# Depth of the ring of split value tiles that feeds the closing accumulation matmuls of a two-layer CIN kernel

A Trainium2 kernel in raw Bass, reviewed for correctness before it was run.

## The reference

~~~python
import numpy as np
import jax
import jax.numpy as jnp
def _softmax(x, axis=-1):
    return jax.nn.softmax(x, axis=axis)
def _gelu(x):
    return jax.nn.gelu(x, approximate=True)
def _silu(x):
    return jax.nn.silu(x)
def _sigmoid(x):
    return jax.nn.sigmoid(x)
def _layernorm(x, axis=-1, eps=1e-05):
    m = jnp.mean(x, axis=axis, keepdims=True)
    v = jnp.var(x, axis=axis, keepdims=True)
    return (x - m) / jnp.sqrt(v + eps)
def _scatter_add(tgt, idx, src, axis=0):
    return tgt.at[idx].add(src)
def _segment_sum(src, seg, n):
    return jax.ops.segment_sum(src, seg, n)
kernel_name = 'mk_rec_standalone_d1_rec_r8_721921'
def setup_inputs(seed: int=0):
    np.random.seed(seed)
    _w = jnp.asarray
    def _rec_inputs():
        import jax
        import jax.numpy as jnp
        _rk = jax.random.key(seed)
        r_inputs = -0.000886322 + 1.00077 * jax.random.normal(jax.random.fold_in(_rk, 1), (512, 26, 32), jnp.float32)
        return r_inputs
    r_inputs = _rec_inputs()
    def _L0_rec_setup():
        import jax, jax.numpy as jnp
        import numpy as np
        M_FIELDS = 26
        H1 = 128
        H2 = 128
        BATCH = 256
        EMB_K = 32
        def _cin_layer(x_prev, x0, W, b):
            return jnp.einsum('bik,bjk,hij->bhk', x_prev, x0, W) + b[None, :, None]
        key = jax.random.key(seed)
        k0, k1, k2, k3, k4 = jax.random.split(key, 5)
        inputs = jax.random.normal(k0, (BATCH, M_FIELDS, EMB_K), dtype=jnp.float32)
        W1 = jax.random.normal(k1, (H1, M_FIELDS, M_FIELDS), dtype=jnp.float32) * 0.05
        b1 = jax.random.normal(k2, (H1,), dtype=jnp.float32) * 0.05
        W2 = jax.random.normal(k3, (H2, H1, M_FIELDS), dtype=jnp.float32) * 0.05
        b2 = jax.random.normal(k4, (H2,), dtype=jnp.float32) * 0.05
        return {'inputs': inputs, 'W1': W1, 'b1': b1, 'W2': W2, 'b2': b2}
    _L0_rec_all = _L0_rec_setup()
    _L0_rec_in = {k: v for k, v in _L0_rec_all.items() if k in ('W1', 'b1', 'W2', 'b2')}
    del _L0_rec_all
    return {'r_inputs': r_inputs, 'L0_rec_W1': _L0_rec_in['W1'], 'L0_rec_b1': _L0_rec_in['b1'], 'L0_rec_W2': _L0_rec_in['W2'], 'L0_rec_b2': _L0_rec_in['b2']}
def reference(r_inputs, L0_rec_W1, L0_rec_b1, L0_rec_W2, L0_rec_b2):
    import jax
    import jax.numpy as jnp
    def _L0_rec_ref(inputs, W1, b1, W2, b2):
        import jax, jax.numpy as jnp
        import numpy as np
        M_FIELDS = 26
        H1 = 128
        H2 = 128
        BATCH = 256
        EMB_K = 32
        def _cin_layer(x_prev, x0, W, b):
            return jnp.einsum('bik,bjk,hij->bhk', x_prev, x0, W) + b[None, :, None]
        x1 = _cin_layer(inputs, inputs, W1, b1)
        x2 = _cin_layer(x1, inputs, W2, b2)
        res = jnp.concatenate([x1, x2], axis=1)
        return jnp.sum(res, axis=-1)
    y = _L0_rec_ref(r_inputs, L0_rec_W1, L0_rec_b1, L0_rec_W2, L0_rec_b2)
    return y
_drawn_inputs = setup_inputs
def setup_inputs(seed=0):
    import zlib
    import numpy as np
    out = dict(_drawn_inputs(seed))
    spreads = {}
    factors = {}
    for name, (base, spread) in spreads.items():
        noise = np.random.default_rng([zlib.crc32(name.encode()), seed]).standard_normal(out[name].shape)
        drawn = base * np.exp(spread * noise) if base else spread * noise
        out[name] = jnp.asarray(drawn.astype(out[name].dtype))
    for name, factor in factors.items():
        out[name] = (out[name] * factor).astype(out[name].dtype)
    return out
~~~

## The kernel before

This version passed the check below.

~~~python
from contextlib import ExitStack
import numpy as np
import concourse.bass as bass
from concourse import mybir
F32 = mybir.dt.float32
F32R = mybir.dt.float32r
ACT = mybir.ActivationFunctionType
ALU = mybir.AluOpType
BATCH, M, K = 512, 26, 32
H = 128
MC = M + 1
BL = 128 // K
GROUPS = BATCH // BL
GB = 16
BLOCKS = GROUPS // GB
HALF = M // 2
def tri(n):
    return n * (n + 1) // 2
FIELD_PAIRS = tri(HALF)
SIZES = [FIELD_PAIRS, FIELD_PAIRS + 1 + HALF]
CC = FIELD_PAIRS
COLS = [0, SIZES[0]]
PAIRS = sum(SIZES)
CROSS = HALF * HALF
W_SIZES = [FIELD_PAIRS, FIELD_PAIRS + 1]
W_COLS = [0, FIELD_PAIRS + CROSS]
WEIGHTS = sum(W_SIZES) + CROSS
W_ROWS = -(-WEIGHTS // 128)
PART = 4
W2_LOADS = [(0, M // PART // 2 * PART), (M // PART // 2 * PART, M)]
W2_PARTS = [(j, min(j + PART, M)) for j in range(0, M, PART)]
PLACE = [128 - FIELD_PAIRS, 128]
INNER_ORDER = [[[12, 9], [11, 10], [8, 6], [7, 0], [5, 4], [3, 2, 1]],
               [[12, 7, 0], [11, 8, 1], [10, 9, 2], [6, 5, 4, 3]]]
def inner_starts(n):
    starts, ends, at = {}, [], 0
    for ks in INNER_ORDER[n]:
        for k in ks:
            starts[k] = at
            at += tri(k + 1)
        while len(ends) * PLACE[n] < at:
            ends.append(min((len(ends) + 1) * PLACE[n], at))
        at = len(ends) * PLACE[n]
    return starts, ends
def common_pieces(starts, cuts):
    return [(max(a0, b0), min(a1, b1), i, t)
            for i, (a0, a1) in enumerate(zip(starts, starts[1:]))
            for t, (b0, b1) in enumerate(zip(cuts, cuts[1:])) if max(a0, b0) < min(a1, b1)]
INNER_AT, INNER_ROWS, INNER_MOVES = [], [], []
for half in range(2):
    starts, ends = inner_starts(half)
    assert sorted(starts) == list(range(HALF))
    INNER_AT.append(starts)
    INNER_ROWS.append([end - place * PLACE[half] for place, end in enumerate(ends)])
    INNER_MOVES.append(sorted(
        ((max(at, t * PLACE[half]) - at, min(at + tri(k + 1), (t + 1) * PLACE[half]) - at, k, t,
          max(at, t * PLACE[half]) - t * PLACE[half])
         for k, at in starts.items() for t in range(len(ends))
         if max(at, t * PLACE[half]) < min(at + tri(k + 1), (t + 1) * PLACE[half])), key=lambda m: m[3:]))
HIGH_TILES = len(INNER_ROWS[1])
LOW_ROWS = [FIELD_PAIRS + rows for rows in INNER_ROWS[0]]
INNER_SUMS = [len(rows) * place for rows, place in zip(INNER_ROWS, PLACE)]
SECOND_ROW = [SIZES[0], SIZES[1], 0]
SECOND_CUTS = [0, 128 - SIZES[0], (256 - PAIRS) // HALF * HALF, CROSS]
SECOND_MOVES = common_pieces([HALF * a for a in range(HALF + 1)], SECOND_CUTS)
SECOND_ROWS = [row + c1 - c0 for row, c0, c1 in zip(SECOND_ROW, SECOND_CUTS, SECOND_CUTS[1:])]
assert len(LOW_ROWS) == HALF and max(SECOND_ROWS) <= 128
BANK = 512
BANKS = 8
WIDTH = BL * MC
PER_BANK = BANK // WIDTH
FILLS = 2 * GB // PER_BANK
C_PER_BANK = BANK // H
SLOTS = [HALF, HALF + 1]
LOW_FILLS = [(s, min(s + C_PER_BANK, HALF)) for s in range(0, HALF, C_PER_BANK)]
C_FILLS = LOW_FILLS + [(HALF, HALF + 1)]
D_FILL = FILLS
BLOCK1_FILL = D_FILL + M
C_FILL = BLOCK1_FILL + FILLS
REST_FILL = C_FILL + len(C_FILLS) - 2 * FILLS
SUM_BANKS = [REST_FILL % BANKS, (REST_FILL + 1) % BANKS]
EVACUATED_D = D_FILL + 2 * M
BLOCK1_EVACUATED = BLOCK1_FILL + M
C_EVACUATED = C_FILL + M
REST_EVACUATED = REST_FILL + M
INNER_FILL = REST_FILL + FILLS * BLOCKS + 2
SPLIT = HALF + HIGH_TILES
SPLIT_ROWS = LOW_ROWS + INNER_ROWS[1]
SPLIT_GROUPS = LOW_FILLS + [(HALF, SPLIT)]
FIRST_VALUES = 4
X1_PLACE = 3
X1_KEPT = 10
HIGH_TURN = 8
RING = 3
LOW_TURN = 2
assert len(W2_PARTS) < FILLS
assert GB % PER_BANK == 0 and FILLS % BANKS == 0 and max(SIZES) <= 128 and HIGH_TILES <= C_PER_BANK
INNER_EVACUATED = REST_EVACUATED + FILLS * BLOCKS
HIGH_EVACUATED = INNER_EVACUATED - FILLS // 2
def build(nc, x_cols, w_pairs, w1_t, w2_t, b2, eye, factors, out_t):
    with ExitStack() as ctx:
        def sb(name, shape, dtype=F32):
            return ctx.enter_context(nc.sbuf_tensor(name, shape, dtype))
        def sem(name):
            return ctx.enter_context(nc.semaphore(name))
        x_dense = sb("x_dense", [128, GROUPS, MC])
        x_diag = sb("x_diag", [128, 2, BL, GB, MC])
        moments = sb("moments", [128, 2 * MC, BATCH])
        w_hi = sb("w_hi", [128, W_ROWS, 128], F32R)
        w_lo = sb("w_lo", [128, W_ROWS, 128], F32R)
        u_t = sb("u_t", [128, 3, H])
        ident = sb("ident", [128, H])
        b2_raw = sb("b2_raw", [128, 1])
        b2_k = sb("b2_k", [128, 1])
        warm = sb("warm", [128, 1])
        factor = sb("factor", [128, HALF + 1 + HIGH_TILES])
        d_own = [sb(f"d_own{n}", [128, HALF, W_SIZES[n]]) for n in range(2)]
        with (nc.sbuf_tensor("w2_hi", [128, M, H], F32R) as w2_hi,
              nc.sbuf_tensor("w2_lo", [128, M, H], F32R) as w2_lo):
            pass
        low_sum = sb("low_sum", [128, HALF, 128])
        coef = sb("coef", [128, sum(SLOTS) + HIGH_TILES, H])
        res = sb("res", [128, 2, BATCH])
        with (nc.sbuf_tensor("value_hi", [128, RING, BATCH], F32R) as value_hi,
              nc.sbuf_tensor("value_lo", [128, RING, BATCH], F32R) as value_lo,
              nc.sbuf_tensor("coef_hi", [128, SPLIT, H], F32R) as coef_hi,
              nc.sbuf_tensor("coef_lo", [128, SPLIT, H], F32R) as coef_lo):
            pass
        prods = [sb(f"prods{slot}", [128, GB, PAIRS]) for slot in range(2)]
        ps = ctx.enter_context(nc.psum_tensor("ps", [128, BANKS, BANK], F32))
        early = 2 * GB * BL
        raw = moments[:, :, early:early + H]
        w2_raw = raw[:, 0:M, :]
        w_raw = raw[:, M:M + 2 * W_ROWS, :]
        w_sum = w_raw[:, 0:W_ROWS, :]
        u_t_raw = raw[:, M + 2 * W_ROWS:M + 2 * W_ROWS + 6, :]
        late = BATCH // 2
        d_cross = moments[:, 0:M, late:late + CROSS].rearrange("p j (a b) -> p j a b", b=HALF)
        d_other = [moments[:, M + HALF * (1 - n):M + HALF * (2 - n),
                           late + SIZES[1]:late + SIZES[1] + W_SIZES[n]]
                   for n in range(2)]
        high_sum = moments[:, M + HALF:M + HALF + SLOTS[1], late:late + SIZES[1]]
        second = x_diag[:, 0].rearrange("p a g m -> p (a g m)")[:, 0:BATCH]
        inner_sums = res[:, :, :].rearrange("p a b -> p (a b)")[:, 0:sum(INNER_SUMS)]
        inner_sum = [inner_sums[:, 0:INNER_SUMS[0]], inner_sums[:, INNER_SUMS[0]:]]
        NG = HIGH_TILES * BATCH
        x_flat = x_dense[:, :, :].rearrange("p g m -> p (g m)")
        gathered = x_flat[:, 0:NG].rearrange("p (t b) -> p t b", b=BATCH)
        def split_values(u, rows):
            return moments[0:rows, HALF + u, :] if u < HALF else gathered[0:rows, u - HALF, :]
        def split_coefs(u0, u1):
            first = u0 if u0 < HALF else u0 + SLOTS[1]
            return coef[:, first:first + u1 - u0, :]
        w_loaded = sem("w_loaded")
        w2_loaded = [sem("w2_loaded0"), sem("w2_loaded1")]
        w2_hi_ready = sem("w2_hi_ready")
        w2_lo_ready = sem("w2_lo_ready")
        small_loaded = sem("small_loaded")
        x_first = sem("x_first")
        x_second = sem("x_second")
        x_rest = sem("x_rest")
        diag_zeroed = sem("diag_zeroed")
        diag_copied = sem("diag_copied")
        diag_loaded = [sem("diag_loaded0"), sem("diag_loaded1")]
        w_split = sem("w_split")
        u_ready = sem("u_ready")
        constant_zeroed = sem("constant_zeroed")
        cross_part = sem("cross_part")
        own_kept = sem("own_kept")
        inner_zeroed = sem("inner_zeroed")
        inner_part = [sem("inner_part0"), sem("inner_part1")]
        inner_ready = [sem("inner_ready0"), sem("inner_ready1")]
        low_ready = sem("low_ready")
        gathered_low = [sem(f"gathered_low{m}") for m in range(len(LOW_FILLS))]
        gathered_high = sem("gathered_high")
        ones_set = sem("ones_set")
        high_summed = sem("high_summed")
        low_summed = sem("low_summed")
        high_prods0 = sem("high_prods0")
        low_prods0 = sem("low_prods0")
        prods_ready = sem("prods_ready")
        weights_filled = sem("weights_filled")
        filled = sem("filled")
        evacuated = sem("evacuated")
        cross_ready = sem("cross_ready")
        coef_hi_ready = sem("coef_hi_ready")
        coef_lo_ready = sem("coef_lo_ready")
        value_hi_ready = sem("value_hi_ready")
        value_lo_ready = sem("value_lo_ready")
        value_used = sem("value_used")
        first_sum = sem("first_sum")
        b2_ready = sem("b2_ready")
        res_ready = sem("res_ready")
        stored = sem("stored")
        def bank(n):
            return ps[:, n % BANKS, :]
        def half_products(eng, t, slot, n, g0=0, g1=GB):
            x = x_dense[:, bass.ds(t * GB + g0, g1 - g0), :]
            lo = n * HALF
            out = prods[slot][:, g0:g1, COLS[n]:COLS[n] + SIZES[n]]
            for b in range(HALF):
                last = eng.tensor_tensor(
                    out[:, :, tri(b):tri(b + 1)], x[:, :, lo:lo + b + 1],
                    x[:, :, lo + b:lo + b + 1].to_broadcast([128, g1 - g0, b + 1]), ALU.mult)
            if n:
                last = eng.tensor_tensor(
                    out[:, :, CC + 1:], x[:, :, HALF:M],
                    x[:, :, M:MC].to_broadcast([128, g1 - g0, HALF]), ALU.mult)
            return last
        def inner_coefs(eng, queue, n):
            d = d_own[n]
            for k in range(HALF):
                for j in range(k + 1):
                    at = INNER_AT[n][k] + tri(j)
                    last = eng.tensor_tensor(inner_sum[n][:, at:at + j + 1], d[:, j, tri(k):tri(k) + j + 1],
                                             d[:, 0:j + 1, tri(k) + j], ALU.add)
            last.then_inc(inner_part[n], 1)
            queue.wait_ge(inner_part[n], 1)
            for k in range(HALF):
                part = inner_sum[n][:, INNER_AT[n][k]:INNER_AT[n][k] + tri(k + 1)]
                last = eng.tensor_tensor(part, part, d[:, k, 0:tri(k + 1)], ALU.add)
            last.then_inc(inner_ready[n], 1)
        block = ctx.enter_context(nc.Block())
        @block.sync
        def _(sp):
            def load_diag(t, slot):
                for bl in range(BL):
                    rows = slice(K * bl, K * (bl + 1))
                    sp.dma_start(x_diag[rows, slot, bl].rearrange("p g m -> p (g m)"),
                                 x_cols[rows, bass.ds(t * (GB * MC), GB * MC)]).then_inc(diag_loaded[slot], 16)
            sp.dma_start(x_flat[:, 0:GB * MC], x_cols[:, 0:GB * MC]).then_inc(x_first, 16)
            sp.dma_start(w_raw, w_pairs.rearrange("p (r c) -> p r c", c=128)).then_inc(w_loaded, 16)
            sp.dma_start(x_flat[:, GB * MC:2 * GB * MC], x_cols[:, GB * MC:2 * GB * MC]).then_inc(x_second, 16)
            for part, (j0, j1) in enumerate(W2_LOADS):
                sp.dma_start(w2_raw[:, j0:j1, :], w2_t[:, j0 * H:j1 * H].rearrange("p (r c) -> p r c", c=H)
                             ).then_inc(w2_loaded[part], 16)
            sp.dma_start(u_t_raw, w1_t.rearrange("p (r c) -> p r c", c=H)).then_inc(small_loaded, 16)
            sp.dma_start(ident[:, :], eye).then_inc(small_loaded, 16)
            sp.dma_start(b2_raw[:, :], b2).then_inc(small_loaded, 16)
            sp.dma_start(factor[:, :], factors).then_inc(small_loaded, 16)
            sp.wait_ge(diag_zeroed, 2)
            load_diag(1, 1)
            sp.dma_start(x_flat[:, 2 * GB * MC:], x_cols[:, 2 * GB * MC:]).then_inc(x_rest, 16)
            with sp.Fori(1, BLOCKS // 2) as i:
                for slot in range(2):
                    sp.wait_ge(filled, i * (2 * FILLS) + (slot - 1) * FILLS)
                    load_diag(2 * i + slot, slot)
            def gather_high(moves):
                for r0, r1, k, t, row in moves:
                    sp.dma_start(gathered[row:row + r1 - r0, t, :], moments[r0:r1, MC + HALF + k, :]
                                 ).then_inc(gathered_high, 16)
            sp.wait_ge(prods_ready, 2 * (BLOCKS - 1))
            sp.wait_ge(evacuated, HIGH_EVACUATED)
            gather_high([move for move in INNER_MOVES[1] if move[3] == 0])
            sp.wait_ge(evacuated, INNER_EVACUATED)
            for r0, r1, k, t, row in INNER_MOVES[0]:
                row += FIELD_PAIRS
                sp.dma_start(moments[row:row + r1 - r0, HALF + t, :], moments[r0:r1, k, :]
                             ).then_inc(gathered_low[t // C_PER_BANK], 16)
            gather_high([move for move in INNER_MOVES[1] if move[3] > 0])
            for n in range(2):
                sp.wait_ge(res_ready, n + 1)
                sp.dma_start(out_t[n], res[:, n, :]).then_inc(stored, 16)
            sp.wait_ge(stored, 32)
        @block.gpsimd
        def _(pool):
            nc.gpsimd.memset(x_diag[:, 0], 0.0).then_inc(diag_zeroed, 1)
            pool.wait_ge(x_first, 16)
            half_products(nc.gpsimd, 0, 0, 0).then_inc(low_prods0, 1)
            for m, (j0, j1) in enumerate(W2_PARTS):
                pool.wait_ge(w2_hi_ready, m + 1)
                nc.gpsimd.tensor_tensor(w2_lo[:, j0:j1, :], w2_raw[:, j0:j1, :], w2_hi[:, j0:j1, :].bitcast(F32),
                                        ALU.subtract).then_inc(w2_lo_ready, 1)
            nc.gpsimd.memset(x_diag[:, 1], 0.0).then_inc(diag_zeroed, 1)
            nc.gpsimd.memset(high_sum[:, 0:HALF, CC:CC + 1], 0.0).then_inc(constant_zeroed, 1)
            nc.gpsimd.memset(high_sum[:, HALF, 0:CC + 1], 0.0).then_inc(constant_zeroed, 1)
            pool.wait_ge(own_kept, M)
            nc.gpsimd.memset(inner_sums, 0.0).then_inc(inner_zeroed, 1)
            pool.wait_ge(inner_zeroed, 1)
            inner_coefs(nc.gpsimd, pool, 0)
            pool.wait_ge(inner_ready[0], 1)
            pool.wait_ge(low_summed, 1)
            nc.gpsimd.tensor_copy(low_sum[:, :, FIELD_PAIRS:],
                                  inner_sum[0].rearrange("p (s r) -> p s r", r=PLACE[0])).then_inc(low_ready, 1)
            pool.wait_ge(evacuated, HIGH_EVACUATED)
            places = (moments[:, M, :], moments[:, MC + M, :], second)
            for r0, r1, a, t in SECOND_MOVES:
                row = SECOND_ROW[t] + r0 - SECOND_CUTS[t]
                b = CC + 1 + r0 - HALF * a
                pool.dma_start(places[t][row:row + r1 - r0, :],
                               moments[b:b + r1 - r0, MC + a, :]).then_inc(cross_ready, 16)
        @block.vector
        def _(dve):
            for p in prods:
                nc.vector.memset(p[:, :, COLS[1] + CC:COLS[1] + CC + 1], 1.0).then_inc(ones_set, 1)
            dve.wait_ge(x_first, 16)
            half_products(nc.vector, 0, 0, 1, 0, GB // 2).then_inc(high_prods0, 1)
            half_products(nc.vector, 0, 0, 1, GB // 2, GB).then_inc(high_prods0, 1)
            dve.wait_ge(w_loaded, 16)
            nc.vector.tensor_tensor(w_sum, w_sum, w_raw[:, W_ROWS:, :], ALU.add).then_inc(w_split, 1)
            dve.wait_ge(w_split, 1)
            nc.vector.tensor_copy(w_hi[:, :, :], w_sum).then_inc(w_split, 1)
            dve.wait_ge(w_split, 2)
            nc.vector.tensor_tensor(w_lo[:, :, :], w_sum, w_hi[:, :, :].bitcast(F32), ALU.subtract
                                    ).then_inc(w_split, 1)
            dve.wait_ge(x_second, 16)
            for n in (1, 0):
                half_products(nc.vector, 1, 1, n).then_inc(prods_ready, 1)
            dve.wait_ge(small_loaded, 64)
            nc.vector.tensor_tensor(u_t[:, :, :], u_t_raw[:, 0:3, :], u_t_raw[:, 3:6, :], ALU.add).then_inc(u_ready, 1)
            nc.vector.tensor_scalar(b2_k[:, :], b2_raw[:, :], float(K), None, ALU.mult).then_inc(b2_ready, 1)
            for j in range(M):
                n = j // HALF
                dve.wait_ge(evacuated, D_FILL + 2 * (j + 1))
                nc.vector.tensor_copy(
                    d_own[n][:, j % HALF, :],
                    bank(D_FILL + j)[:, W_COLS[n]:W_COLS[n] + W_SIZES[n]]).then_inc(own_kept, 1)
                if n:
                    c = j - HALF
                    nc.vector.tensor_tensor(low_sum[:, :, tri(c):tri(c + 1)],
                                            d_cross[:, c, 0:c + 1, :].rearrange("p a b -> p b a"),
                                            d_cross[:, 0:c + 1, c, :].rearrange("p a b -> p b a"), ALU.add)
                    last = nc.vector.tensor_tensor(high_sum[:, 0:HALF, tri(c):tri(c + 1)],
                                                   d_cross[:, HALF + c, :, 0:c + 1],
                                                   d_cross[:, HALF:HALF + c + 1, :, c].rearrange("p b a -> p a b"),
                                                   ALU.add)
            last.then_inc(cross_part, 1)
            dve.wait_ge(cross_part, 1)
            dve.wait_ge(constant_zeroed, 2)
            dve.wait_ge(own_kept, M)
            nc.vector.tensor_copy(high_sum[:, HALF, CC + 1:], d_own[1][:, :, CC]).then_inc(high_summed, 1)
            for n, sums, summed in ((1, high_sum, high_summed), (0, low_sum, low_summed)):
                part = sums[:, 0:HALF, 0:W_SIZES[n]]
                nc.vector.tensor_tensor(part, part, d_other[n], ALU.add).then_inc(summed, 1)
            dve.wait_ge(x_rest, 16)
            with dve.Fori(1, BLOCKS // 2) as i:
                for slot in range(2):
                    t = 2 * i + slot
                    for f, n in enumerate((1, 0)):
                        dve.wait_ge(filled, t * FILLS + ((f + 1) * (FILLS // 2) - 2 * FILLS))
                        half_products(nc.vector, t, slot, n).then_inc(prods_ready, 1)
            dve.wait_ge(inner_zeroed, 1)
            inner_coefs(nc.vector, dve, 1)
            def coefs_low(g, u0, u1):
                dve.wait_ge(coef_hi_ready, g + 1)
                nc.vector.tensor_tensor(coef_lo[:, u0:u1, :], split_coefs(u0, u1),
                                        coef_hi[:, u0:u1, :].bitcast(F32), ALU.subtract).then_inc(coef_lo_ready, 1)
            for g, (u0, u1) in enumerate(LOW_FILLS):
                coefs_low(g, u0, u1)
            for u in range(SPLIT):
                if u == FIRST_VALUES:
                    coefs_low(len(LOW_FILLS), HALF, SPLIT)
                rows = SPLIT_ROWS[u]
                dve.wait_ge(value_hi_ready, u + 1)
                nc.vector.tensor_tensor(value_lo[0:rows, u % RING, :], split_values(u, rows),
                                        value_hi[0:rows, u % RING, :].bitcast(F32), ALU.subtract
                                        ).then_inc(value_lo_ready, 1)
        @block.tensor
        def _(pe):
            def fill_banks(slot, fills, first_bank, left=None, before=None):
                for f in fills:
                    n = 1 - f // (FILLS // 2)
                    if left is not None:
                        pe.wait_ge(left, before + (f + 1 - BANKS))
                    for g in range(PER_BANK):
                        gg = f % (FILLS // 2) * PER_BANK + g
                        last = nc.tensor.matmul(
                            bank(first_bank + f)[0:SIZES[n], g * WIDTH:(g + 1) * WIDTH],
                            prods[slot][:, gg, COLS[n]:COLS[n] + SIZES[n]],
                            x_diag[:, slot, :, gg, :], start=True, stop=True)
                    last.then_inc(filled, 1)
            def block_moments(slot, first_bank, left, before, ready, diag_count):
                pe.wait_ge(diag_loaded[slot], diag_count)
                for n in range(2):
                    pe.wait_ge(prods_ready, ready + n)
                    fill_banks(slot, range(n * (FILLS // 2), (n + 1) * (FILLS // 2)), first_bank, left, before)
            pe.wait_ge(ones_set, 2)
            pe.wait_ge(diag_copied, BL)
            for part in range(2):
                pe.wait_ge(high_prods0, part + 1)
                fill_banks(0, range(part * (FILLS // 4), (part + 1) * (FILLS // 4)), 0)
            pe.wait_ge(low_prods0, 1)
            fill_banks(0, range(FILLS // 2, FILLS), 0)
            pe.wait_ge(w_split, 3)
            for j in range(M):
                n = D_FILL + j
                if j % PART == 0:
                    pe.wait_ge(w2_lo_ready, j // PART + 1)
                if j >= BANKS:
                    pe.wait_ge(own_kept, j - BANKS + 1)
                else:
                    pe.wait_ge(evacuated, n - BANKS + 1)
                out = bank(n)[:, 0:WEIGHTS]
                hi, lo = (w[:, :, :].rearrange("p r c -> p (r c)")[:, 0:WEIGHTS] for w in (w_hi, w_lo))
                nc.tensor.matmul(out, w2_hi[:, j, :], hi, start=True, stop=False)
                nc.tensor.matmul(out, w2_hi[:, j, :], lo, start=False, stop=False)
                nc.tensor.matmul(out, w2_lo[:, j, :], hi, start=False, stop=True).then_inc(weights_filled, 1)
            block_moments(1, BLOCK1_FILL, own_kept, M, 1, 16 * BL)
            def turn(fill, pieces):
                for i, piece in enumerate(pieces):
                    last = nc.tensor.transpose(bank(fill)[0:piece.shape[1], i * H:(i + 1) * H], piece,
                                               ident[:, :])
                last.then_inc(weights_filled, 1)
            pe.wait_ge(small_loaded, 64)
            pe.wait_ge(high_summed, 2)
            for m, (s0, s1) in enumerate(C_FILLS):
                pe.wait_ge(evacuated, C_EVACUATED + m - BANKS + 1)
                turn(C_FILL + m, [high_sum[:, s, 0:W_SIZES[1] if s < HALF else SIZES[1]] for s in range(s0, s1)])
            with pe.Fori(1, BLOCKS // 2) as i:
                for slot in range(2):
                    block_moments(slot, REST_FILL, evacuated, i * (2 * FILLS) + (REST_EVACUATED + FILLS * slot),
                                  i * 4 + (2 * slot - 1), (i + slot) * (16 * BL))
            pe.wait_ge(evacuated, HIGH_EVACUATED)
            for s in range(SLOTS[1]):
                if s == LOW_TURN:
                    pe.wait_ge(evacuated, INNER_EVACUATED)
                    pe.wait_ge(low_ready, 1)
                    for m, (s0, s1) in enumerate(LOW_FILLS):
                        turn(INNER_FILL + m, [low_sum[:, l, :] for l in range(s0, s1)])
                if s == HIGH_TURN:
                    pe.wait_ge(inner_ready[1], 1)
                    turn(INNER_FILL + len(LOW_FILLS),
                         [inner_sum[1][:, t * 128:(t + 1) * 128] for t in range(HIGH_TILES)])
                rows, third = (W_SIZES[1], s) if s < HALF else (SIZES[1], M)
                nc.tensor.matmul(ps[:, SUM_BANKS[1], :], coef[0:rows, HALF + s, :], moments[0:rows, MC + third, :],
                                 start=s == 0, stop=False)
            for u in range(SPLIT):
                for g, (u0, u1) in enumerate(SPLIT_GROUPS):
                    if u == u0:
                        pe.wait_ge(coef_lo_ready, g + 1)
                pe.wait_ge(value_lo_ready, u + 1)
                rows, place = SPLIT_ROWS[u], u % RING
                for c, v in ((coef_hi, value_hi), (coef_hi, value_lo), (coef_lo, value_hi)):
                    last = nc.tensor.matmul(ps[:, SUM_BANKS[1], :], c[0:rows, u, :], v[0:rows, place, :],
                                            start=False, stop=u == SPLIT - 1 and c is coef_lo)
                last.then_inc(value_used, 1)
                if u == X1_PLACE:
                    pe.wait_ge(u_ready, 1)
                    pe.wait_ge(cross_ready, 16 * len(SECOND_MOVES))
                    for t, values in enumerate((moments[:, M, :], moments[:, MC + M, :], second)):
                        last = nc.tensor.matmul(ps[:, SUM_BANKS[0], :], u_t[0:SECOND_ROWS[t], t, :],
                                                values[0:SECOND_ROWS[t], :], start=t == 0, stop=t == 2)
                    last.then_inc(first_sum, 1)
        @block.scalar
        def _(act):
            act.wait_ge(ones_set, 2)
            nc.scalar.activation(warm[:, :], prods[1][:, 0, COLS[1] + CC:COLS[1] + CC + 1], ACT.Copy)
            act.wait_ge(diag_zeroed, 1)
            act.wait_ge(x_first, 16)
            for bl in range(BL):
                rows = slice(K * bl, K * (bl + 1))
                nc.scalar.activation(x_diag[rows, 0, bl], x_dense[rows, 0:GB, :], ACT.Copy
                                     ).then_inc(diag_copied, 1)
            def keep_bank(t, f, first_bank):
                nb = PER_BANK * BL
                n, q = 1 - f // (FILLS // 2), f % (FILLS // 2)
                act.wait_ge(filled, t * FILLS + (f + 1))
                nc.scalar.activation(
                    moments[0:SIZES[n], MC * n:MC * (n + 1), bass.ds(t * (GB * BL) + q * nb, nb)],
                    bank(first_bank + f)[0:SIZES[n], 0:PER_BANK * WIDTH].rearrange("p (b m) -> p m b", m=MC),
                    ACT.Copy).then_inc(evacuated, 1)
            for f in range(FILLS):
                keep_bank(0, f, 0)
                if f and f <= len(W2_PARTS):
                    j0, j1 = W2_PARTS[f - 1]
                    act.wait_ge(w2_loaded[j1 > W2_LOADS[0][1]], 16)
                    nc.scalar.activation(w2_hi[:, j0:j1, :], w2_raw[:, j0:j1, :], ACT.Copy
                                         ).then_inc(w2_hi_ready, 1)
            for j in range(M):
                act.wait_ge(weights_filled, j + 1)
                n = 1 - j // HALF
                nc.scalar.activation(moments[:, j, late:late + CROSS],
                                     bank(D_FILL + j)[:, FIELD_PAIRS:FIELD_PAIRS + CROSS],
                                     ACT.Copy).then_inc(evacuated, 1)
                nc.scalar.activation(d_other[n][:, j % HALF, :],
                                     bank(D_FILL + j)[:, W_COLS[n]:W_COLS[n] + W_SIZES[n]],
                                     ACT.Copy).then_inc(evacuated, 1)
            for f in range(FILLS):
                keep_bank(1, f, BLOCK1_FILL)
            act.wait_ge(small_loaded, 64)
            for m, (s0, s1) in enumerate(C_FILLS):
                act.wait_ge(weights_filled, M + m + 1)
                rows = W_SIZES[1] if s0 < HALF else SIZES[1]
                nc.scalar.activation(
                    coef[0:rows, HALF + s0:HALF + s1, :].rearrange("p s h -> p (s h)"),
                    bank(C_FILL + m)[0:rows, 0:(s1 - s0) * H], ACT.Copy,
                    scale=factor[0:rows, HALF:HALF + 1]).then_inc(evacuated, 1)
            with act.Fori(1, BLOCKS // 2) as i:
                for slot in range(2):
                    for f in range(FILLS):
                        keep_bank(2 * i + slot, f, REST_FILL)
            def keep_turned(fill, place, slot, column):
                nc.scalar.activation(coef[:, slot, :], bank(fill)[:, place * H:(place + 1) * H], ACT.Copy,
                                     scale=factor[:, column:column + 1]).then_inc(evacuated, 1)
            def coefs_high(u0, u1):
                act.wait_ge(evacuated, INNER_EVACUATED + u1)
                nc.scalar.activation(coef_hi[:, u0:u1, :], split_coefs(u0, u1), ACT.Copy
                                     ).then_inc(coef_hi_ready, 1)
            for m, (s0, s1) in enumerate(LOW_FILLS):
                act.wait_ge(weights_filled, M + len(C_FILLS) + m + 1)
                for s in range(s0, s1):
                    keep_turned(INNER_FILL + m, s - s0, s, s)
                coefs_high(s0, s1)
            for u in range(SPLIT):
                if u == FIRST_VALUES:
                    act.wait_ge(weights_filled, M + len(C_FILLS) + len(LOW_FILLS) + 1)
                    for t in range(HIGH_TILES):
                        keep_turned(INNER_FILL + len(LOW_FILLS), t, sum(SLOTS) + t, HALF + 1 + t)
                    coefs_high(HALF, SPLIT)
                if u == X1_KEPT:
                    act.wait_ge(first_sum, 1)
                    nc.scalar.activation(res[:, 0, :], ps[:, SUM_BANKS[0], :], ACT.Copy).then_inc(res_ready, 1)
                if u < HALF and u % C_PER_BANK == 0:
                    m = u // C_PER_BANK
                    act.wait_ge(gathered_low[m], 16 * sum(t // C_PER_BANK == m for _, _, _, t, _ in INNER_MOVES[0]))
                if u == HALF:
                    act.wait_ge(gathered_high, 16 * len(INNER_MOVES[1]))
                if u >= RING:
                    act.wait_ge(value_used, u - RING + 1)
                rows = SPLIT_ROWS[u]
                nc.scalar.activation(value_hi[0:rows, u % RING, :], split_values(u, rows), ACT.Copy
                                     ).then_inc(value_hi_ready, 1)
            act.wait_ge(b2_ready, 1)
            act.wait_ge(value_used, SPLIT)
            nc.scalar.activation(res[:, 1, :], ps[:, SUM_BANKS[1], :], ACT.Identity,
                                 bias=b2_k[:, 0:1]).then_inc(res_ready, 1)
def kernel(r_inputs, L0_rec_W1, L0_rec_b1, L0_rec_W2, L0_rec_b2):
    import concourse.bacc as bacc
    from concourse.bass_utils import run_bass_kernel_spmd
    x, w1, b1, w2, b2 = (np.asarray(a) for a in (r_inputs, L0_rec_W1, L0_rec_b1, L0_rec_W2, L0_rec_b2))
    x_cols = np.ones((BL, K, GROUPS, MC), np.float32)
    x_cols[..., :M] = x.reshape(GROUPS, BL, M, K).transpose(1, 3, 0, 2)
    pairs = np.zeros((2, H, W_ROWS * 128), np.float32)
    for n, lo in enumerate((0, HALF)):
        for b in range(HALF):
            at = W_COLS[n] + tri(b)
            pairs[0, :, at:at + b + 1] = w1[:, lo:lo + b + 1, lo + b]
            pairs[1, :, at:at + b + 1] = w1[:, lo + b, lo:lo + b + 1]
    pairs[0, :, W_COLS[1] + CC] = b1
    cross = pairs[:, :, FIELD_PAIRS:FIELD_PAIRS + CROSS]
    cross[0] = w1[:, :HALF, HALF:].reshape(H, CROSS)
    cross[1] = w1[:, HALF:, :HALF].transpose(0, 2, 1).reshape(H, CROSS)
    w1_t = np.zeros((128, 2, 3, H), np.float32)
    for n in range(2):
        w1_t[:W_SIZES[n], :, n, :] = pairs[:, :, W_COLS[n]:W_COLS[n] + W_SIZES[n]].transpose(2, 0, 1)
        for b in range(HALF):
            w1_t[tri(b) + b, 1, n, :] = 0.0
    for t in range(3):
        part = cross[:, :, SECOND_CUTS[t]:SECOND_CUTS[t + 1]].transpose(2, 0, 1)
        w1_t[SECOND_ROW[t]:SECOND_ROW[t] + len(part), :, t, :] = part
    factors = np.ones((128, HALF + 1 + HIGH_TILES), np.float32)
    for b in range(HALF):
        factors[tri(b) + b, :HALF + 1] = 1 / 2
    for n, (row, column) in enumerate(((FIELD_PAIRS, 0), (0, HALF + 1))):
        for k in range(HALF):
            for j in range(k + 1):
                for i in range(j + 1):
                    place, at = divmod(INNER_AT[n][k] + tri(j) + i, PLACE[n])
                    factors[row + at, column + place] = 1 / (1, 2, 6)[3 - len({i, j, k})]
    arrays = {
        "x_cols": x_cols.reshape(128, GROUPS * MC),
        "w_pairs": pairs.transpose(1, 0, 2).reshape(H, -1),
        "w1_t": w1_t.reshape(128, -1),
        "w2_t": w2.transpose(1, 2, 0).reshape(H, M * H),
        "b2": b2.reshape(H, 1),
        "eye": np.eye(H, dtype=np.float32),
        "factors": factors,
    }
    arrays = {name: np.ascontiguousarray(a) for name, a in arrays.items()}
    nc = bacc.Bacc("TRN2", target_bir_lowering=False, num_devices=1)
    args = [nc.dram_tensor(name, a.shape, F32, kind="ExternalInput").ap() for name, a in arrays.items()]
    out = nc.dram_tensor("out_t", (2, H, BATCH), F32, kind="ExternalOutput").ap()
    build(nc, *args, out)
    got = run_bass_kernel_spmd(nc, [arrays], core_ids=[0]).results[0]["out_t"]
    return np.ascontiguousarray(got.transpose(2, 0, 1).reshape(BATCH, 2 * H))
~~~

## The change

The last phase adds matmuls over 17 value tiles to the second layer's sum. Each tile is split into a high and a low float32r part, by ScalarE and VectorE respectively, and kept in a small ring that TensorE drains. The change deepens that ring from three places to five, so that ScalarE and VectorE can run further ahead of TensorE and the matmul stream waits less for its operands.

~~~diff
--- before.py
+++ after.py
@@ -90,9 +90,9 @@
 FIRST_VALUES = 4
 X1_PLACE = 3
 X1_KEPT = 10
 HIGH_TURN = 8
-RING = 3
+RING = 5
 LOW_TURN = 2
 assert len(W2_PARTS) < FILLS
 assert GB % PER_BANK == 0 and FILLS % BANKS == 0 and max(SIZES) <= 128 and HIGH_TILES <= C_PER_BANK
 INNER_EVACUATED = REST_EVACUATED + FILLS * BLOCKS
~~~

## The check

The check is the build for the chip, then a run in the instruction-level simulator with its race detector on. The run must end, and the outputs must be finite and agree with the reference within bounds. The ways it can end:

A. it passes
B. a data race: two accesses to the same memory (SBUF, PSUM or DRAM) that nothing orders, a PSUM bank conflict among them
C. a semaphore race: a wait that different increments can meet, or an increment or clear that is not ordered with a wait and can change what the wait sees
D. deadlock or hang: instructions wait on each other for ever, whether the build finds the cycle, the simulator stops, or the run times out
E. NaN or inf turns up in an output or on the way
F. wrong values: finite, but they differ from the reference by more than the check allows
G. a read of memory that was never written or still holds another tile's data, or an access out of bounds
H. the build refuses the kernel: no space, an operand or instruction that the hardware rules do not allow, or a check of the builder such as low-precision accumulation
I. the chip stops the program with an error

## The review, before the run

`RING` appears in five kinds of place: the shapes of `value_hi` and `value_lo`, the index `u % RING` on three engines, and ScalarE's guard `if u >= RING: act.wait_ge(value_used, u - RING + 1)`.

**Ring protocol, safe.** Tile u reuses the place of tile u-5, and the wait asks for `value_used` >= u-4, which TensorE reaches after its matmuls on tile u-5. VectorE writes `value_lo` only after `value_hi_ready` u+1, so it inherits that order. TensorE waits `value_lo_ready` u+1, which covers both halves. Each semaphore has one producer and 17 increments, and the last wait is `value_used` >= `SPLIT` = 17.

**Progress, safe.** ScalarE writes tiles 0 to 3 without waiting for `value_used`. At u = 4 it waits for the high turn, which TensorE issues at `s == HIGH_TURN`, before its u loop. VectorE's `coefs_low` at u = 4 needs `coef_hi_ready` 5, which ScalarE gives before its own tile 4. `first_sum` comes from TensorE's u = 3 and is awaited at u = 10. No cycle appears.

**Overlay with `prods`, order safe.** The four split tensors are opened in a `with` whose body is `pass`, and `prods` then takes the freed bytes. The new layout from the overlay's base is:
- `value_hi` 0–10240
- `value_lo` 10240–20480
- `coef_hi` 20480–29184
- `coef_lo` 29184–37888

The two `prods` end at 25088. ScalarE has waited for every `filled` in `keep_bank` before it writes here, and VectorE follows through `coef_hi_ready` or `value_hi_ready`. Nothing is allocated in SBUF after `prods`, so the tail lands on no other tensor.

**Numerics, PSUM and operands.** Matmul order, start and stop flags, banks and dtypes are unchanged. Partition rows still come from `SPLIT_ROWS`.

**SBUF space, the least trustworthy place.** `BATCH` is 512, so one ring place costs 2048 bytes per partition in each of two tensors. Bytes per partition live when the overlay is opened:
- `x_dense` 128·27·4 = 13824, and `x_diag` 13824
- `moments` 54·512·4 = 110592
- `w_hi`, `w_lo`, `u_t` 3·1536 = 4608, and `ident` 512
- `b2_raw`, `b2_k`, `warm`, `factor` 84
- `d_own` 4732 + 4784 = 9516
- `low_sum`, `coef`, `res` 6656 + 15872 + 4096 = 26624

The sum is 179584. `HIGH_TILES` is 4, so `SPLIT` is 17 and `coef_hi` plus `coef_lo` take 17408.

With `RING = 3` the values take 12288, and the peak is 179584 + 12288 + 17408 = 209280. With `RING = 5` they take 20480, and the peak is 217472.

The Trainium skill's SBUF page gives trn2 224 KiB per partition, of which about 208 KiB (212992 bytes) is usable after the 16 KiB scratch for DMA descriptors. The old peak fits with 3712 bytes to spare. The new one is over by 4480. Even four places would need 213376 and miss by 384.

Overlaying saves nothing of the ring's growth here, because the four split tensors must coexist at the moment they are opened, and that moment is already the kernel's peak. `w2_hi` and `w2_lo` (26624 together) were released earlier and are already covered by `low_sum`, `coef` and `res`. Padding of the small tensors can only add to the total.

The remaining doubt is whether the builder withholds the scratch from raw allocations. The kernel issues DMAs from GpSimd, which keep descriptor rings in that carveout, so it should be reserved. If all 224 KiB were open, 217472 would fit and the rest of the change would hold.

Chances: A 7%, B 2%, C 0.5%, D 0.5%, E 0.5%, F 0.5%, G 1%, H 87.5%, I 0.5%.

Forecast: H

## The result

The version was refused by the build.

~~~text
AssertionError: ran out of SBUF while allocating tensor coef_lo (dt.float32r[128, 17, 128]); need 8704B, have 3936B (base=225408, top=229344)
  line 573, in kernel: build(nc, *args, out)
  line 127, in build: nc.sbuf_tensor("coef_lo", [128, SPLIT, H], F32R) as coef_lo):
~~~

## Why

The fault is one constant, `RING = 5`. It sets the size of two tensors, `value_hi` and `value_lo`, each `[128, RING, BATCH]` in float32r with `BATCH = 512`. One ring place costs 2048 bytes per partition in each tensor. Going from three places to five adds 2 · 2 · 2048 = 8192 bytes.

These two are opened in one `with` together with `coef_hi` and `coef_lo`, whose body is `pass`. The block exists only to give the four tensors addresses that `prods` then reuses. While it is opened, all four must fit on top of everything still allocated.

The earlier tensors take 179584 bytes. The two value tensors add 20480 and `coef_hi` adds 8704, giving 208768. The message puts the start of `coef_lo` at base=225408, which is 16640 higher.

The difference fits the 16 KiB descriptor scratch (16384) plus 256 bytes. Rounding each tensor up to 64 bytes would also sum to exactly 256, which may be a coincidence:
- 60 for each of `b2_raw`, `b2_k` and `warm`
- 56 for `factor`
- 4 and 16 for the two `d_own`

This split of the 16640 is inferred; the message does not state it.

From base to top=229344 there are 3936 bytes, and `coef_lo` needs 17 · 128 · 4 = 8704. The allocation is short by 4768, so the builder stops there. The first three tensors of the block fitted. `coef_lo` is named because it comes last, though its own size did not change.

With `RING = 3` the same base would be 225408 − 8192 = 217216. `coef_lo` would then end at 225920, with 3424 bytes to spare. That agrees with the earlier version having passed.

No repair is shown. The smallest one is to put `RING = 3` back, which is exactly the version that passed the check, and it removes the fault itself. `RING = 4` would not do. By the same arithmetic the base becomes 221312, `coef_lo` would end at 230016, and it would miss by 672 bytes (not run).

Keeping five places needs at least 4768 bytes from elsewhere at the moment the block is opened. Shrinking `prods` would not help, because it is allocated after the block closes and its 25088 bytes are smaller than the block.

The ring's indexing and waits, such as `act.wait_ge(value_used, u - RING + 1)`, have nothing to do with the refusal. They read as consistent for five places, but the build stopped before any of them ran. The evidence therefore does not settle whether the deeper ring is correct or faster.

## On a chip

The harm is real in the sense that the layout does not exist: from the message's base, `coef_lo` would end at 234112, past the 229376 bytes per partition that the Trainium skill's SBUF page gives as active on trn2, with an unbacked address hole above. Taking the 16 KiB descriptor scratch instead would make the bytes fit, but the kernel issues DMAs from GpSimd, and the skill's DMA page places their descriptor rings in that carveout. Nothing reached a chip here, since the build refused the kernel.

## The review in hindsight

The review named the cause and the letter. The deciding step was to total what is live when the overlay block is opened, "the four split tensors must coexist at the moment they are opened", rather than treating an overlay as free. It then compared the total with the usable 208 KiB rather than with the full 224 KiB.

Its figures were slightly optimistic. It put the excess at 4480 bytes, and the message gives 4768. The missing 288 are 256 by which the base lies above the tensors' sum plus the scratch, and 32 because top lies 32 below 229376. The review said that padding "can only add to the total", so the direction was covered. Its margins of 3712 for three places and 384 for four shift by the same 288, to 3424 and 672, without changing either verdict.

The doubt it left open, whether the builder withholds the scratch, is answered, by inference, from the base in the message. That base lies 16640 above the tensors' own sum, and without such an offset `coef_lo` would have fitted.

## What to carry to other kernels

When a change deepens a ring or adds buffers, multiply the bytes per place by the number of places added and by the number of tensors that share the depth, and, where those tensors are live at the allocation's peak, add that to the peak before tracing any semaphore. Tensors opened together only to reserve overlay addresses all count at once, and the one named in the refusal may be merely the last. On trn2 budget about 208 KiB per partition, as the SBUF page says, and leave a few hundred bytes of room, since 288 more were taken here.
